# A change to a kernel

A Trainium2 kernel in Tile. Each change is traced through the code before it is run; then its result is given, and at the end why.

## The inputs

The reference program's inputs, by name, type and shape:

~~~text
L0_attn_hidden_states: float32 [16, 512, 128]
L0_attn_w_attn: float32 [384, 128]
L0_attn_b_attn: float32 [384]
L0_attn_w_proj: float32 [128, 128]
L0_attn_b_proj: float32 [128]
L0_ffn_Wg: float32 [128, 8]
L0_ffn_bg: float32 [8]
L0_ffn_W1: float32 [8, 128, 512]
L0_ffn_b1: float32 [8, 512]
L0_ffn_W2: float32 [8, 512, 128]
L0_ffn_b2: float32 [8, 128]
L1_attn_w_Q: float32 [128, 128]
L1_attn_w_K: float32 [128, 128]
L1_attn_w_V: float32 [128, 128]
L1_ffn_w_gate: float32 [352, 128]
L1_ffn_w_up: float32 [352, 128]
L1_ffn_w_down: float32 [128, 352]
~~~

## The kernel

This version passes the check below. Parts that the changes do not touch are left out, as marked.

~~~python
import math
from contextlib import ExitStack
import concourse.bass as bass
import concourse.tile as tile
from concourse import mybir
from concourse._compat import with_exitstack
F32 = mybir.dt.float32
BF16 = mybir.dt.bfloat16
I32 = mybir.dt.int32
F32R = mybir.dt.float32r
AF = mybir.ActivationFunctionType
ALU = mybir.AluOpType
AX = mybir.AxisListType
PSUM = bass.MemoryType.PSUM
P = 128
H = 16
D = 8
# ... lines 18 to 49 left out
):
    nc = tc.nc
    B, S, E = x_in.shape
    NC = S // P
    NE, _, DFF = w1.shape
    NF = DFF // P
    TS = 512
    CAP = B * S + TS
    NT = 2 * B * S // TS + NE - 1
    ROW = E + 3
    I = w_gate.shape[0]
    SCALE = float(D) ** -0.5
    cp = ctx.enter_context(tc.tile_pool(name="const", bufs=1))
    cst = cp.tile([P, C_END], F32, name="cst")
    nc.sync.dma_start(out=cst, in_=consts)
    ident = cst[:, C_ID : C_ID + P]
    xs = []
# ... lines 67 to 74 stand in the diff
    nc.scalar.dma_start(out=bqk_sb, in_=bqk)
    bv_sb = cp.tile([E, 1], F32, name="bv_sb")
    nc.scalar.dma_start(out=bv_sb, in_=bv.rearrange("o e -> e o"))
    wproj_sb = cp.tile([E, E], F32, name="wproj_sb")
    nc.scalar.dma_start(out=wproj_sb, in_=wproj)
    bproj_sb = cp.tile([1, E], F32, name="bproj_sb")
    nc.scalar.dma_start(out=bproj_sb, in_=bproj)
    wg_sb = cp.tile([E, NE], F32, name="wg_sb")
    nc.gpsimd.dma_start(out=wg_sb, in_=wg)
    bg_bc = cp.tile([P, 1, NE], F32, name="bg_bc")
    nc.gpsimd.dma_start(out=bg_bc[:, 0, :], in_=bg.partition_broadcast(P))
# ... lines 86 to 88 left out
    IC = 4
    IP = I // IC
# ... lines 91 to 97 left out
    nc.vector.tensor_copy(
        mask_bf, cst[:, C_MQ : C_MQ + P].unsqueeze(1).to_broadcast([P, 2, P])
# ... lines 100 to 109 left out
    slots = cp.tile([P, B, 2, NC], I32, name="slots")
# ... lines 111 to 115 left out
    rev = cst[:, C_REV : C_REV + NE].unsqueeze(1)
    first = cp.tile([P, NE], F32, name="first")
    nc.vector.tensor_scalar(
        first, cst[:, C_REV : C_REV + NE], -float(CAP), float(NE * CAP), ALU.mult, ALU.add
    )
    free = cp.tile([P, NE], F32, name="free")
    nc.vector.tensor_copy(free, first)
    last = {}
    def in_order(ins, queue="pe", passing=False):
        if queue in last:
            tc.add_manual_dep(
                ins.ins, last[queue].name,
                mybir.DependencyInfo(
                    mybir.DependencyClass.NoSync, mybir.DependencyReason.DATA
                ),
                reason="in_order",
            )
        if not passing:
            last[queue] = ins.ins
        return ins
    class Lane:
        def __init__(self, engine, queue):
            self.engine, self.queue = engine, queue
        def __getattr__(self, name):
            f = getattr(self.engine, name)
            def call(*args, **kw):
                ins = f(*args, **kw)
                return in_order(ins, self.queue) if self.queue in strict else ins
# ... lines 144 to 149 stand in the diff
        def stats():
            t = pool.tile([P, NC, 6], F32, tag="ln_st", name="ln_st")
            for c in range(NC):
                vec.bn_stats(t[:, c, :], xb[:, c, :])
            st["t"] = t
        def moments():
            mv = pool.tile([P, NC, 2], F32, tag="ln_mv", name="ln_mv")
            for c in range(NC):
                vec.bn_aggr(mv[:, c, :], st["t"][:, c, :])
            ve = pool.tile([P, NC], F32, tag="ln_ve", name="ln_ve")
# ... lines 160 to 166 stand in the diff
                nm, st["mv"][:, :, 0], -1.0, st["rstd"], ALU.mult, ALU.mult
            )
            st["nm"] = nm
        def apply(part):
            if part == 0:
                st["to"] = (
                    pool.tile([P, NC, E], F32, tag="xn", name="xn") if xn is None else xn()
                )
            to = st["to"]
            for c in range(NC // 2 * part, NC // 2 * (part + 1)):
                act.activation(
                    to[:, c, 0:E], xb[:, c, :], AF.Identity,
# ... lines 179 to 185 stand in the diff
        mv = pool.tile([P, NC, 2], F32, tag="ln_mv", name="ln_mv")
        for c in range(NC):
            ins = nc.vector.bn_stats(st[:, c, :], xb[:, c, :])
            if turns:
                in_order(ins, queue="dve")
        for c in range(NC):
            nc.vector.bn_aggr(mv[:, c, :], st[:, c, :])
        ve = pool.tile([P, NC], F32, tag="ln_ve", name="ln_ve")
        nc.vector.tensor_scalar(ve, mv[:, :, 1], EPS, None, ALU.add)
        rstd = pool.tile([P, NC], F32, tag="ln_rstd", name="ln_rstd")
        in_order(nc.gpsimd.tensor_tensor(rstd, ve, mhalf, ALU.pow), queue="pool")
        nm = pool.tile([P, NC], F32, tag="ln_nm", name="ln_nm")
        nc.vector.tensor_scalar(nm, mv[:, :, 0], -1.0, None, ALU.mult)
        if xn is None:
            xn = pool.tile([P, NC, E], F32, tag="xn", name="xn")
        if by_act:
            nc.vector.tensor_tensor(nm, nm, rstd, ALU.mult)
            for c in range(NC):
                nc.scalar.activation(
                    xn[:, c, 0:E], xb[:, c, :], AF.Identity,
                    bias=nm[:, c : c + 1], scale=rstd[:, c : c + 1],
                )
            return xn
        for c in range(NC):
            ins = (by or nc.gpsimd).tensor_scalar(
                xn[:, c, 0:E],
                xb[:, c, :],
                nm[:, c : c + 1],
                rstd[:, c : c + 1],
                ALU.add,
                ALU.mult,
            )
            if by is None:
                in_order(ins, queue="pool")
        return xn
    def mm(out, lhsT, rhs, start=True, stop=True):
        return in_order(nc.tensor.matmul(out, lhsT, rhs, start=start, stop=stop))
    def turn_to(out, src):
        return in_order(nc.tensor.transpose(out, src, ident))
    def transposed(pool, psum, src, tag, copy):
        ps = psum("ps_t")
        for c in range(NC):
            turn_to(ps[:, c * P : (c + 1) * P], src[:, c, 0:P])
        dst = pool.tile([P, S], F32, tag=tag, name=tag)
        copy(dst, ps)
        return dst
    def table(name, shape, dtype=F32):
        return cp.tile(shape, dtype, name=name)
    steps = table("steps", [P, 1, NT], I32)
    nc.gpsimd.iota(steps, pattern=[[0, 1], [1, NT]], base=0, channel_multiplier=0)
# ... lines 236 to 240 left out
    held = table("held", [P, NE, 1])
# ... lines 242 to 263 left out
    def plan_tiles(pool):
# ... lines 265 to 280 left out
        vec.tensor_tensor(
            past, stept.to_broadcast(wide), sofar.unsqueeze(1).to_broadcast(wide), ALU.is_ge
        )
        vec.tensor_reduce(kth, past, AX.X, ALU.add)
        vec.tensor_tensor(
            past, past, level.rearrange("p k o -> p o k").to_broadcast(wide), ALU.mult
        )
        vec.tensor_reduce(spot, past, AX.X, ALU.add)
        vec.tensor_tensor(spot, stept, spot, ALU.subtract)
        wide = [P, NT, NE]
        vec.tensor_tensor(
            has[:, 0], owned.rearrange("p e o -> p o e").to_broadcast(wide),
            kth.to_broadcast(wide), ALU.is_gt,
        )
        v = summed(has, NE, lambda u, i, j: has[:, u, :, i:j])
        vec.tensor_tensor(has[:, v], has[:, v], spot.to_broadcast(wide), ALU.is_le)
        vec.tensor_reduce(who, has[:, v], AX.X, ALU.add)
        vec.tensor_scalar(code, who[:, :, 0], -1.0, float(NE), ALU.mult, ALU.add)
        vec.tensor_tensor(
            has[:, 1 - v], rev.to_broadcast(wide), code.unsqueeze(2).to_broadcast(wide),
# ... lines 301 to 303 left out
        vec.tensor_tensor(
            mine, has[:, 1 - v], held.rearrange("p e o -> p o e").to_broadcast(wide), ALU.mult
        )
        vec.tensor_reduce(spot, mine, AX.X, ALU.add)
        vec.tensor_scalar(spot, spot, -float(TS), 0.0, ALU.add, ALU.max)
        vec.tensor_scalar(kth, kth, float(TS), None, ALU.mult)
        vec.tensor_tensor(row, kth[:, :, 0], spot[:, :, 0], ALU.min)
        vec.scalar_tensor_tensor(row, who[:, :, 0], float(CAP), row, ALU.mult, ALU.add)
        vec.tensor_copy(plan[:, 0, :], row[0:1, :])
        vec.tensor_scalar(who, who, float(NE - 1), None, ALU.min)
        vec.tensor_copy(plan[:, 1, :], who[0:1, :, 0])
    def clear(e):
        nc.sync.dma_start(
# ... lines 317 to 323 stand in the diff
            t = pool.tile([P, 2 * NC, n], dtype, tag=tag, name=tag, bufs=1)
            return t[:, 0:M, :]
        def bc(t):
            return t.to_broadcast([P, M, NE])
        revs = rev.to_broadcast([P, M, NE])
        def rows_tile(u):
            st[u] = pool.tile([P, NC, ROW], F32, tag="xg", name="xg", bufs=3)
# ... lines 331 to 356 stand in the diff
            eq = small("g_eq")
            vec.tensor_tensor(eq, p, bc(m), ALU.is_equal)
            vec.tensor_tensor(eq, eq, revs, ALU.mult)
            st["m", k], st["eq"] = m, eq
        def placed(k):
            r = small(f"g_r{k}", 1)
            vec.tensor_reduce(r, st["eq"], AX.X, ALU.max)
            oh = small(f"g_oh{k}")
            vec.tensor_tensor(oh, revs, bc(r), ALU.is_equal)
            st["r", k], st["o", k] = r, oh
        def first_of_two():
            marked(st["lg"], 1)
            placed(1)
        def second_of_two():
# ... lines 371 to 378 stand in the diff
            vec.tensor_tensor(d, st["m", 2], st["m", 1], ALU.subtract)
            act.activation(d, d, AF.Exp)
            st["both"], st["d"] = t, d
        def place():
            t = st["both"]
            ps = for_dve("ps_n")[:, 0, 0 : (M + 1) * NE]
            mm(ps[:, 0 : M * NE], tri[:, 0, :], t.rearrange("p m e -> p (m e)"), stop=False)
            p3 = ps.rearrange("p (m e) -> p m e", e=NE)
            for m in range(M):
                n = max(M - 1 - m, 1)
                mm(
                    p3[:, m + 1 : m + 1 + n, :], tri[:, 1 if m + 1 < M else 2, :],
                    t[:, m : m + 1, :].to_broadcast([P, n, NE]),
# ... lines 392 to 394 left out
        def taken():
            p3 = st["p3"]
            pos = small("g_eq")
            vec.tensor_tensor(pos, p3[:, 0:M, :], free.unsqueeze(1).to_broadcast([P, M, NE]), ALU.add)
            vec.tensor_tensor(free, pos[:, M - 1, :], p3[:, M, :], ALU.add)
            st["pos"] = pos
        def slot(k):
            o = st["o", k]
            vec.tensor_tensor(o, o, st["pos"], ALU.mult)
            r = small(f"g_at{k}", 1)
            vec.tensor_reduce(r, o, AX.X, ALU.add)
            vec.tensor_copy(
                slots[:, b0 : b0 + NG, k - 1, :], r.rearrange("p (u c) o -> p u (c o)", u=NG)
            )
        def shares():
            d = st["d"]
            w = small("g_w", 1)
            vec.tensor_scalar(w, d, 1.0, None, ALU.add)
            vec.reciprocal(w, w)
            vec.tensor_tensor(d, d, w, ALU.mult)
            st["w"] = w
        def fill(u):
            w, d = st["w"], st["d"]
            at = slice(u * NC, (u + 1) * NC)
            to = st[u]
            vec.tensor_tensor(to[:, :, E + 1 : E + 2], w[:, at], d[:, at], ALU.subtract)
            vec.tensor_copy(to[:, :, E + 2 : E + 3], d[:, at])
            vec.tensor_copy(to[:, :, E : E + 1], st["r", 1][:, at])
        def send(u, k, c):
            ins = in_order(nc.gpsimd.indirect_dma_start(
                out=x_rows[:, :],
                out_offset=bass.IndirectOffsetOnAxis(
                    ap=slots[:, b0 + u, k, c : c + 1], axis=0
                ),
                in_=st[u][:, c, :],
                in_offset=None,
            ), queue="pool", passing=True)
# ... lines 432 to 446 stand in the diff
        actx = ExitStack()
        front = actx.enter_context(tc.tile_pool(name=f"attn{layer}", bufs=2))
        pool = front
        keep = actx.enter_context(tc.tile_pool(name=f"keep{layer}", bufs=1))
        dram = actx.enter_context(
            tc.tile_pool(name=f"dram{layer}", bufs=2, space=bass.MemoryType.DRAM)
        )
        ps_s = actx.enter_context(tc.tile_pool(name=f"ps_s{layer}", bufs=2, space=PSUM))
        ring = {}
        def own_ring():
            ps_c = actx.enter_context(tc.tile_pool(name=f"ps_c{layer}", bufs=4, space=PSUM))
            ring["act"] = lambda name: ps_c.tile([P, S], F32, tag="c", name=name)
        if causal:
            own_ring()
        NP = 8
        NHF = 4
        NQK = 4
        def for_dve(name):
            return ps_s.tile([P, 2, S], F32, tag="s", name=name)
        def for_act(name):
            return ring["act"](name)
        wp = keep.tile([E, 2, E], F32, name="wp")
        def weights_turned():
            for t in range(2):
                vec.tensor_copy(
                    wp[:, t, :].rearrange("e (j d p) -> e j d p", j=2, d=D),
                    w_sb[:, t * E : (t + 1) * E].rearrange("e (j p d) -> e j d p", j=2, d=D),
                )
        if causal:
            bp = keep.tile([E, 2], F32, name="bp")
            for j in range(2):
                nc.sync.dma_start(
                    out=bp[64 * j : 64 * (j + 1), :],
                    in_=bqk[64 * j : 64 * (j + 1), :].rearrange("(p d) t -> d p t", d=D),
# ... lines 481 to 492 stand in the diff
            vec.tensor_scalar(pat, pat, -1.0, None, ALU.mult)
        zrow = dram.tile([4, 1, NC, P], F32, name="zrow", tag="zrow", bufs=1)
        nc.sync.dma_start(
            out=zrow[:, 0], in_=zeros[0:4, :, 0:P].to_broadcast([4, NC, P])
        )
        qs, ks, vas = [], [], []
        def strips(n):
            q = keep.tile([P, NHF, S], F32R, name=f"q{n}")
            in_order(nc.gpsimd.memset(q.bitcast(F32), 0.0), queue="pool")
            k = keep.tile([P, NHF, S], F32R, name=f"k{n}")
            vec.tensor_copy(
                k.rearrange("p n s -> p (n s)"), pat.to_broadcast([P, NHF * S])
            )
            qs.append(q)
            ks.append(k)
        def value_columns(n):
            va = keep.tile([P, NC, H, 32], F32, name=f"va{n}")
            in_order(nc.gpsimd.memset(va, 0.0), queue="pool")
            in_order(nc.gpsimd.memset(va[:, :, :, D : D + 1], 1.0), queue="pool")
# ... lines 512 to 517 stand in the diff
            def norm():
                st["xn"] = layernorm(front, b, turns=True)
            def turn():
                st["xnT"] = transposed(front, for_act, st["xn"], "xnT", act.copy)
            def split(t):
                if causal:
                    if t == 0:
                        st["ps"] = for_dve("ps_qk")
                    ps = st["ps"][:, t, :]
                else:
                    ps = for_act("ps_qk")
                mm(ps, wp[:, t, :], st["xnT"])
                hi = front.tile([P, S], F32R, tag="hi", name=f"hi{t}")
                lo = front.tile([P, S], F32R, tag="lo", name=f"lo{t}")
                st["split", t] = ps, hi, lo
                if causal:
                    return
                full = front.tile([P, S], F32, tag="full", name=f"full{t}", bufs=1)
                nc.scalar.copy(full, ps)
                nc.scalar.copy(hi, ps)
                in_order(
                    nc.gpsimd.tensor_tensor(lo, full, hi.bitcast(F32), ALU.subtract),
                    queue="pool",
# ... lines 541 to 545 left out
            def low(t):
                ps, hi, lo = st["split", t]
                vec.scalar_tensor_tensor(
                    lo, ps, bp[:, t : t + 1], hi.bitcast(F32), ALU.add, ALU.subtract
                )
                parted(t)
            def parted(t):
                parts = []
                for u, part in enumerate(st["split", t][1:]):
                    d = dram.tile([P, S], F32, tag=f"d{t}{u}", name=f"d{t}{u}")
                    nc.sync.dma_start(out=d, in_=part.bitcast(F32))
                    parts.append(d.rearrange("(a p) n -> a p n", p=NP))
                st[t] = parts
            def spread(hf):
                n = (2 * b + hf) % NQK
                cols = slice(NHF * hf, NHF * (hf + 1))
                for dst, parts, order in ((qs[n], st[0], (0, 0, 1, 1)), (ks[n], st[1], (0, 1, 0, 1))):
                    for c in range(4):
                        ins = nc.sync.dma_start(
                            out=dst[c::D].bitcast(F32), in_=parts[order[c]][:, cols, :]
                        )
                if b < 2 and causal:
                    in_order(ins, queue="sp")
                nc.sync.dma_start(out=qs[n][SM::SM_STEP].bitcast(F32), in_=zrow.rearrange("l o c p -> l o (c p)").to_broadcast([4, NHF, S]))
# ... lines 570 to 600 stand in the diff
            )
        def strip(j):
            return slice(64 * j, 64 * (j + 1))
        def row_max(b, g, c, pairs):
            hv = halves[b, g // 2]
            n = (c + 1) * P if causal else S
            ps = for_dve("ps_max")
            p0 = 2 * (g % 2) + pairs[0]
            m = len(pairs)
            for u in range(m):
                for j in range(2):
                    r = strip(j)
                    mm(
                        ps[:, j, u * n : (u + 1) * n],
                        hv["q"][r, p0 + u, c * P : (c + 1) * P], hv["k"][r, p0 + u, 0:n],
                        start=u == 0, stop=not causal,
                    )
            s4 = ps[:, :, 0 : m * n].rearrange("p j (u n) -> p j u n", u=m)
            if causal:
                for j in range(2):
                    mm(s4[:, j, :, n - P : n], ident_bf, mask_bf[:, 0:m, :], start=False)
            in_order(
                nc.vector.tensor_reduce(hv["mx"][:, c, :, p0 : p0 + m], s4, AX.X, ALU.max),
                queue="dve",
            )
        def part_max(b, hf):
            hv = halves[b, hf]
            ml = front.tile([P, NC, 2, 2, NHF], F32R, tag="ml", name="ml")
            vec.tensor_copy(ml[:, :, :, 0, :], hv["mx"])
            vec.tensor_tensor(
                ml[:, :, :, 1, :], hv["mx"], ml[:, :, :, 0, :].bitcast(F32), ALU.subtract
            )
            hv["ml"] = ml
        def put_max(b, hf):
            hv = halves[b, hf]
            ml = hv.pop("ml")
            ps = for_act("ps_mx")
            flat = ml.rearrange("p c j l n -> p c (j l n)").bitcast(F32)
            R = 4 * NHF
            for c in range(NC):
                turn_to(ps[0:R, c * P : (c + 1) * P], flat[:, c, :])
# ... lines 642 to 647 left out
        def main_parts(b, g):
            hv = halves[b, g // 2]
            va = state[b]["va"]
            pts = {}
            acc = {}
            def score(kc, pairs):
# ... lines 654 to 665 left out
                for j, ps in enumerate(tiles):
                    pt = pool.tile([P, S], F32, tag="pt", name="pt", bufs=12)
                    act.activation(pt[:, 0 : m * n], ps[:, 0 : m * n], AF.Exp, scale=SCALE)
                    if causal:
                        head = pt[:, 0 : m * n].rearrange("p (u n) -> p u n", u=m)[:, :, 0:P]
                        in_order(
# ... lines 672 to 675 left out
                            queue="pool",
# ... lines 677 to 679 left out
            def attend(kc):
                if kc == 0:
                    acc[0] = for_act("ps_av")
                av = acc[0]
                q0 = kc * P if causal else 0
                for i in range(2):
                    for j in range(2):
                        s = 2 * j + i
                        mm(
                            av[32 * s : 32 * (s + 1), q0:S],
                            va[:, kc, NP * j + 2 * g + i, :],
                            pts.pop((kc, i, j)),
                            start=kc == 0, stop=kc == NC - 1,
                        )
            def leave():
                t = pool.tile([P, S], F32, tag="av_sb", name="av_sb")
                act.copy(t, acc.pop(0))
                return t
            return score, attend, leave
        def divide(b, g, t):
            st = state[b]
            if g == 0:
                st["at"] = pool.tile([P, NC, E], F32, tag="at", name="at")
            ps = for_dve("ps_d")[:, 0, :]
            for c in range(NC):
                cols = slice(c * P, (c + 1) * P)
                turn_to(ps[:, cols], t[:, cols])
            p3 = ps.rearrange("p (n k) -> p n k", k=32)
            rec = pool.tile([P, NC * 4, 1], F32, tag="rec", name="rec")
            vec.reciprocal(rec, p3[:, :, D : D + 1])
            at = st["at"].rearrange("p c (j n d) -> p (c j) (n d)", j=2, d=D)
            vec.tensor_tensor(
                at[:, :, 2 * D * g : 2 * D * (g + 1)].rearrange("p m (i d) -> p m i d", d=D),
                p3[:, :, 0:D].rearrange("p (m i) d -> p m i d", i=2),
                rec.rearrange("p (m i) o -> p m i o", i=2).to_broadcast([P, NC * 2, 2, D]),
                ALU.mult,
            )
        def turn_back(b):
            if causal:
                state[b]["aT"] = transposed(pool, for_act, state[b]["at"], "aT", act.copy)
        def finish(b):
            at = state[b]["at"]
# ... lines 722 to 732 stand in the diff
                ), queue="pool")
            del state[b]
        LEAD = 3
        G = 4
        groups = [(b, g) for b in range(B) for g in range(G)]
        def parts(blocks):
            return [(0, 1)] if causal and 2 * blocks * P <= S else [(0,), (1,)]
        def max_steps(n):
# ... lines 741 to 747 left out
        def max_done(n, step=None):
            if n < len(groups) and n % 2 == 1:
                at = groups[n][0], (n % G) // 2
                if step is None:
                    part_max(*at)
                    put_max(*at)
                else:
                    soon.setdefault(step, []).append(lambda: part_max(*at))
                    later.setdefault(step, []).append(lambda: put_max(*at))
        soon, later, last_of = {}, {}, {}
        ahead = {}
        if causal:
            pro = {b: prologue(b) for b in range(3)}
# ... lines 761 to 789 stand in the diff
                for fs in max_steps(n):
                    for f in fs:
                        f()
                if n == 2:
                    value_columns(2)
                    run(2, "stats", "moments")
                max_done(n)
            for b in range(2, B):
                if b not in pro:
# ... lines 799 to 808 stand in the diff
        else:
            for b in range(2, B):
                later.setdefault(NC * (G * b - 6) - 8, []).append(lambda b=b: collect(front, b))
            hooks = {}
            def between(i, part, f):
                def run(misc):
                    ring["act"] = misc
                    f()
                hooks.setdefault((i, part), []).append(run)
            def start(b, i):
                norm, turn, q, k, first, values, second = prologue(b)
                between(i, 2, lambda: collect(front, b))
                between(i + 3, 0, norm)
                for m, f in enumerate((turn, q, k, first)):
                    between(i + 4 + m // 2, 2 * (m % 2), f)
                return values, second
            for b in range(B):
                between(2 + 2 * b, 0, lambda b=b: places_back(front, b))
            between(0, 2, weights_turned)
            between(0, 2, pattern)
            for n in range(3):
                between(1 + n, 2, lambda n=n: strips(n))
            between(4, 2, lambda: value_columns(0))
            values, second = start(0, NE - 1)
            between(NE + 5, 0, values)
            between(NE + 5, 2, second)
# ... lines 835 to 839 left out
            values, second = start(1, 2 * NE - 1)
            moe(hooks)
            pool = actx.enter_context(tc.tile_pool(name="scores", bufs=2))
            keep = actx.enter_context(tc.tile_pool(name="keep", bufs=1))
            own_ring()
            value_columns(1)
            strips(3)
            value_columns(2)
            ahead[1], ahead[2] = values, second
        behind, left = [], []
        gate = {}
        def gate_after(b, step):
# ... lines 852 to 884 stand in the diff
                    if b == B - 2:
# ... lines 886 to 892 stand in the diff
        for n, (b, g) in enumerate(groups):
            nxt = n + LEAD
            if not causal and nxt % G == 1 and nxt // G + 1 < B:
                *first, second = prologue(nxt // G + 1)
                for m, f in enumerate(first):
                    ahead[NC * n + m] = f
                ahead[NC * (n + 2)] = second
            steps = max_steps(nxt)
            score, attend, leave = main_parts(b, g)
            for kc in range(NC):
                now = NC * n + kc
                maxima = steps.pop(0) if steps else []
                scores = [lambda u=u: score(kc, u) for u in parts(NC - kc)]
                for f in soon.pop(now, []):
                    f()
                if maxima:
                    maxima.pop(0)()
                scores.pop(0)()
                if now in ahead:
                    ahead.pop(now)()
                if kc == 2 and left:
                    bb, gg, t = left.pop(0)
# ... lines 915 to 923 stand in the diff
                    f()
                for f in last_of.pop(now, []):
                    f()
                while behind:
                    behind.pop(0)()
                behind.append(lambda kc=kc, f=attend: f(kc))
            behind.append(lambda b=b, g=g, f=leave: left.append((b, g, f())))
            max_done(nxt, NC * (n + 1))
        while behind:
            behind.pop(0)()
        for bb, gg, t in left:
            divide(bb, gg, t)
            if gg == G - 1:
                turn_back(bb)
                finish(bb)
                if causal:
                    gate_after(bb, NC * len(groups))
        for step in sorted({*soon, *later, *last_of}):
            for when in (soon, later, last_of):
# ... lines 943 to 947 left out
    def quantized(pool, src, parts, n, dst, width=None, bufs=None):
# ... lines 949 to 959 left out
        nc.vector.tensor_reduce(mx, blocks(src), AX.X, ALU.max, apply_absolute_value=True)
        sc = small("q_sc")
        nc.vector.tensor_scalar(sc, mx, 1.0 / 6.0, 1e-12, ALU.mult, ALU.max)
# ... lines 963 to 979 left out
    def places_back(pool, b):
# ... lines 981 to 1022 left out
        at = pool.tile(few, F32, tag="pb_at", name="pb_at", bufs=1)
# ... lines 1024 to 1039 left out
    def moe(hooks):
# ... lines 1041 to 1047 left out
        tiles = {}
        def load(i):
            at = nc.sync.value_load(
# ... lines 1051 to 1108 left out
        def ffn_weights():
            parts_ = {}
            def lead(name, w):
                raw = pool.tile([IP, IC, E], F32, tag="raw_w", name="raw_w", bufs=1)
# ... lines 1113 to 1130 left out
            def trail():
                raw = pool.tile([E, I], F32, tag="raw_w", name="raw_d", bufs=1)
# ... lines 1133 to 1172 left out
    def gated_ffn():
        fctx = ExitStack()
        pool = fctx.enter_context(tc.tile_pool(name="ffn", bufs=2))
        ps_g = fctx.enter_context(tc.tile_pool(name="ps_gu", bufs=2, space=PSUM))
        ps_m = fctx.enter_context(tc.tile_pool(name="ps_mf", bufs=3, space=PSUM))
        ps_o = fctx.enter_context(tc.tile_pool(name="ps_of", bufs=1, space=PSUM))
        def misc(name):
            return ps_m.tile([P, S], F32, tag="m", name=name)
        st = {}
        def enter(b):
            xn = layernorm(pool, b, by_act=True)
# ... lines 1184 to 1190 left out
        def hidden(b):
            xqT = transposed(pool, misc, st[b], "xqT", nc.scalar.copy)
            h = pool.tile([P, NC, I], F32, tag="hid", name="hid", bufs=3)
            for c in range(NC):
                cols = slice(c * P, (c + 1) * P)
# ... lines 1196 to 1205 left out
        def leave(b):
# ... lines 1207 to 1214 left out
            for c in range(NC):
                cols = slice(c * P, (c + 1) * P)
# ... lines 1217 to 1221 left out
            xf = xs[b].rearrange("p c e -> p (c e)")
# ... lines 1223 to 1250 left out
def kernel(**inputs):
# ... lines 1252 to 1256 left out
    E = x.shape[-1]
# ... lines 1258 to 1282 left out
    for name, a in host.items():
        a = np.ascontiguousarray(a)
        arrays[f"in_{name}_dram"] = a
        args.append(
            nc.dram_tensor(
# ... lines 1288 to 1290 left out
    args.append(nc.dram_tensor("out_0_dram", x.shape, F32, kind="ExternalOutput").ap())
# ... lines 1292 to 1295 left out
~~~

## The check

Each version is built for the chip and then run in the instruction-level simulator with its race detector on. The run must end, and the outputs must be finite and agree with the reference within bounds. A version can fail by a data race, a semaphore race, a deadlock, NaN or inf, wrong values, a read of memory that it has not written, or a refusal by the build. The simulator fills memory that was never written with NaN and refuses most reads of bytes that still belong to an earlier tile. Tile gives a tile its slot at its first write; tiles of one tag take their slots in the order in which the code first writes them, while other ready work may be reordered; a deadlock over slots is found when the kernel is built. The race detector takes semaphore waits and drains, with what follows from them, as order. Queue order serves between TensorE's matmuls and transposes, except in the row-tile case below; on another engine it does not order a compute instruction's write after an earlier compute instruction's read, whatever the distance. It also counts as data races, when nothing orders them, two engines on one PSUM bank and 32-partition quadrant, reads included; two matmuls from different row tiles of one tiling mode into one bank and quadrant; and two Pool instructions in which different Q7 cores both read or both write the same 16 partitions, the cores being counted from each operand's start partition. A wait on an engine's compute instruction covers its earlier compute instructions. Most reads of SBUF or PSUM bytes last written under another tensor's name are refused, padding included.

## Change 1, to the kernel above

~~~diff
--- before.py
+++ after.py
@@ -67,8 +67,7 @@
     xs = [cp.tile([P, NC, E], F32, name=f"x{b}") for b in range(B)]
     def fetch(b):
         return nc.sync.dma_start(out=xs[b], in_=x_in[b].rearrange("(c p) e -> p c e", p=P))
-    for b in range(2):
-        fetch(b)
+    fetch(0)
     wqkv_sb = cp.tile([E, 3 * E], F32, name="wqkv_sb")
     nc.scalar.dma_start(out=wqkv_sb, in_=wqkv)
     bqk_sb = cp.tile([E, 2], F32, name="bqk_sb")
@@ -144,6 +143,7 @@
             return call
     strict = set()
     vec, act = Lane(nc.vector, "dve"), Lane(nc.scalar, "act")
+    gps = Lane(nc.gpsimd, "pool")
     def layernorm_steps(pool, b, xn=None):
         xb = xs[b]
         st = {}
@@ -160,7 +160,23 @@
             vec.tensor_scalar(ve, mv[:, :, 1], EPS, None, ALU.add)
             rstd = pool.tile([P, NC], F32, tag="ln_rstd", name="ln_rstd")
             in_order(nc.gpsimd.tensor_tensor(rstd, ve, mhalf, ALU.pow), queue="pool")
-            st["mv"], st["rstd"] = mv, rstd
+            st["mv"], st["rstd"], st["ve"] = mv, rstd, ve
+        def spread_of(tag):
+            std = pool.tile([P, NC], F32, tag=tag, name=tag)
+            in_order(nc.gpsimd.tensor_tensor(std, st["ve"], st["rstd"], ALU.mult), queue="pool")
+            st["std"] = std
+        def negate():
+            nm = pool.tile([P, NC], F32, tag="ln_nm", name="ln_nm")
+            vec.tensor_scalar(nm, st["mv"][:, :, 0], -1.0, None, ALU.mult)
+            st["nm"] = nm
+        def apply_all():
+            to = pool.tile([P, NC, E], F32, tag="xn", name="xn")
+            for c in range(NC):
+                in_order(nc.gpsimd.tensor_scalar(
+                    to[:, c, :], xb[:, c, :], st["nm"][:, c : c + 1], st["rstd"][:, c : c + 1],
+                    ALU.add, ALU.mult,
+                ), queue="pool")
+            st["to"] = to
         def shift():
             nm = pool.tile([P, NC], F32, tag="ln_nm", name="ln_nm")
             vec.scalar_tensor_tensor(
@@ -179,7 +195,10 @@
                     bias=st["nm"][:, c : c + 1], scale=st["rstd"][:, c : c + 1],
                 )
             return to
-        return stats, moments, shift, lambda: apply(0), lambda: apply(1)
+        return dict(
+            stats=stats, moments=moments, shift=shift, apply0=lambda: apply(0),
+            apply1=lambda: apply(1), spread_of=spread_of, negate=negate, apply_all=apply_all,
+        ), st
     def layernorm(pool, b, xn=None, by_act=False, by=None, turns=False):
         xb = xs[b]
         st = pool.tile([P, NC, 6], F32, tag="ln_st", name="ln_st")
@@ -317,7 +336,7 @@
             out=rows_of(x_rows, slice(e * CAP, e * CAP + TS)),
             in_=zeros.to_broadcast([P, TS // P, ROW]),
         )
-    def gate_steps(pool, for_act, for_dve, b0, NG):
+    def gate_steps(pool, for_dve, b0, NG, bias_gate):
         M = NG * NC
         st = {}
         def small(tag, n=NE, dtype=F32):
@@ -331,26 +350,13 @@
             return st[u]
         def norm(u):
             return layernorm_steps(pool, b0 + u, lambda: rows_tile(u))
-        def turned(u):
-            st["xnT"] = transposed(pool, for_act, st[u], "xnT", act.copy)
-        def logits(u, part):
-            xnT = st["xnT"]
-            if u == 0 and part == 0:
+        def logits(u, lane, rstd, raw):
+            if u == 0:
                 st["lg"] = small("g_lg")
-            if part == 0:
-                st["ps"] = for_dve("ps_g")[:, 0, 0 : NC * NE]
-            for c in range(NC // 2 * part, NC // 2 * (part + 1)):
-                mm(
-                    st["ps"][:, c * NE : (c + 1) * NE], xnT[:, c * P : (c + 1) * P], wg_sb,
-                    start=c == 0, stop=c == NC - 1,
-                )
-        def logits_out(u):
-            vec.tensor_tensor(
-                st["lg"][:, u * NC : (u + 1) * NC, :],
-                st.pop("ps").rearrange("p (c e) -> p c e", e=NE),
-                bg_bc.to_broadcast([P, NC, NE]),
-                ALU.add,
-            )
+            lg = st["lg"][:, u * NC : (u + 1) * NC, :]
+            lane.tensor_tensor(lg, raw, bias_gate.to_broadcast([P, NC, NE]), ALU.add)
+            lane.tensor_tensor(lg, lg, rstd.unsqueeze(2).to_broadcast([P, NC, NE]), ALU.mult)
+            lane.tensor_tensor(lg, lg, bg_bc.to_broadcast([P, NC, NE]), ALU.add)
         def marked(p, k):
             m = small(f"g_m{k}", 1)
             vec.tensor_reduce(m, p, AX.X, ALU.max)
@@ -371,8 +377,9 @@
             lg = st["lg"]
             vec.scalar_tensor_tensor(lg, st["o", 1], MASKED, lg, ALU.mult, ALU.add)
             marked(lg, 2)
+        def second_placed():
+            placed(2)
         def both():
-            placed(2)
             t = small("g_both", dtype=BF16)
             vec.tensor_tensor(t, st["o", 1], st["o", 2], ALU.add)
             d = small("g_d", 1)
@@ -432,15 +439,15 @@
             tc.declare_no_dep(ins.ins, group="sent", reason="other rows")
             tc.add_to_no_dep_group("sent", ins.ins)
         return dict(
-            norm=norm, turned=turned, logits=logits, logits_out=logits_out, send=send,
-            first_of_two=first_of_two, second_of_two=second_of_two, both=both, place=place,
+            norm=norm, logits=logits, send=send, first_of_two=first_of_two,
+            second_of_two=second_of_two, second_placed=second_placed, both=both, place=place,
             taken=taken, slot=slot, shares=shares, fill=fill,
         )
     SM, SM_STEP = 4, 32
     def attention(layer):
         causal = layer == 0
         if causal:
-            strict.update(("dve", "act"))
+            strict.update(("dve", "act", "pool"))
         else:
             strict.clear()
         w_sb = wqkv_sb if causal else w1q_sb
@@ -481,12 +488,37 @@
                 )
             bv_bc = keep.tile([E, P], F32, name="bv_bc")
             b_bc = keep.tile([P, 1, E], F32, name="b_bc")
-            def bias_rows():
+            EG = E + NE
+            wv = keep.tile([E, EG], F32, name="wv")
+            wo = keep.tile([E, EG], F32, name="wo")
+            bias_gate = keep.tile([P, 1, NE], F32, name="bias_gate")
+            def turned_square(src, name):
+                ps = for_dve("ps_w")[:, 0, 0:P]
+                turn_to(ps, src)
+                t = front.tile([P, S], F32, tag="xnT", name=name)[:, 0:P]
+                vec.tensor_copy(t, ps)
+                return t
+            def gate_weights():
+                mean = front.tile([P, S], F32, tag="xnT", name="mean")[:, 0:P]
+                vec.memset(mean, 1.0 / E)
+                ps = for_dve("ps_w")[:, 0, 0:NE]
+                mm(ps, mean, wg_sb)
+                vec.tensor_tensor(wv[:, E:EG], wg_sb, ps, ALU.subtract)
+                vec.tensor_copy(wv[:, 0:E], w_sb[:, 2 * E : 3 * E])
+            def projection_weights():
                 vec.tensor_copy(bv_bc, bv_sb.to_broadcast([E, P]))
                 ps = for_dve("ps_b")[:, 0, 0:P]
                 mm(ps, bv_bc, wproj_sb, stop=False)
                 mm(ps, ones, bproj_sb, start=False)
                 vec.tensor_copy(b_bc[:, 0, :], ps)
+                vec.tensor_copy(wo[:, 0:E], wproj_sb)
+                for lhs, to in (
+                    (turned_square(wproj_sb, "wprojT"), wo[:, E:EG]),
+                    (turned_square(b_bc[:, 0, :], "b_T"), bias_gate[:, 0, :]),
+                ):
+                    ps = for_dve("ps_w")[:, 0, 0:NE]
+                    mm(ps, lhs, wv[:, E:EG])
+                    vec.tensor_copy(to, ps)
         pat = keep.tile([P, 1], F32, name="pat")
         def pattern():
             vec.tensor_reduce(pat, ident[:, SM::SM_STEP], AX.X, ALU.add)
@@ -512,6 +544,7 @@
             vas.append(va)
         NV = 3
         state = {}
+        raws = {}
         halves = {}
         def prologue(b):
             st = {}
@@ -570,31 +603,59 @@
                 mx = front.tile([P, NC, 2, NHF], F32, tag="mx", name="mx", bufs=3)
                 halves[b, hf] = dict(q=qs[n], k=ks[n], mx=mx)
             def values():
-                ps = for_act("ps_v")
+                va = vas[b % NV]
+                state[b] = dict(va=va)
+                if not causal:
+                    ps = for_act("ps_v")
+                    for c in range(NC):
+                        cols = slice(c * P, (c + 1) * P)
+                        mm(ps[:, cols], st["xnT"][:, cols], w_sb[:, 2 * E : 3 * E])
+                    act.copy(
+                        va.rearrange("p c h d -> p (c h) d")[:, :, 0:D],
+                        ps.rearrange("p (n d) -> p n d", d=D),
+                    )
+                    return
+                ps = for_dve("ps_v")
                 for c in range(NC):
-                    cols = slice(c * P, (c + 1) * P)
-                    mm(ps[:, cols], st["xnT"][:, cols], w_sb[:, 2 * E : 3 * E])
-                va = vas[b % NV]
-                act.copy(
-                    va.rearrange("p c h d -> p (c h) d")[:, :, 0:D],
-                    ps.rearrange("p (n d) -> p n d", d=D),
+                    mm(ps[:, c // 2, EG * (c % 2) : EG * (c % 2 + 1)],
+                       st["xnT"][:, c * P : (c + 1) * P], wv)
+                p4 = ps[:, :, 0 : 2 * EG].rearrange("p b (c e) -> p b c e", e=EG)
+                for u in range(2):
+                    act.copy(
+                        va[:, 2 * u : 2 * u + 2, :, 0:D],
+                        p4[:, u, :, 0:E].rearrange("p c (h d) -> p c h d", d=D),
+                    )
+                raw = front.tile([P, NC, NE], F32, tag="raw", name="raw", bufs=4)
+                vec.tensor_tensor(
+                    raw.rearrange("p (b c) e -> p b c e", b=2), p4[:, :, :, E:EG],
+                    ln["std"].rearrange("p (b c o) -> p b c o", b=2, o=1)
+                    .to_broadcast([P, 2, NC // 2, NE]),
+                    ALU.mult,
                 )
-                state[b] = dict(va=va)
+                state[b]["raw"] = raw
             if causal:
-                stats, moments, shift, apply0, apply1 = layernorm_steps(front, b)
-                def applied():
-                    st["xn"] = apply1()
+                steps, ln = layernorm_steps(front, b)
+                def moments():
+                    steps["moments"]()
+                    steps["spread_of"]("ln_sd")
+                    steps["negate"]()
+                def turn_it():
+                    st["xn"] = ln["to"]
+                    turn()
                 def biased():
                     in_order(nc.gpsimd.tensor_tensor(
                         xs[b], xs[b], b_bc.to_broadcast([P, NC, E]), ALU.add
                     ), queue="pool")
+                def first_moments():
+                    steps["moments"]()
+                    steps["shift"]()
                 return dict(
-                    stats=stats, moments=moments, shift=shift, apply0=apply0, apply1=applied,
-                    turn=turn, biased=biased,
+                    stats=steps["stats"], moments=moments, apply=steps["apply_all"],
+                    first_moments=first_moments, apply0=steps["apply0"], apply1=steps["apply1"],
+                    spread=lambda: steps["spread_of"]("ln_sd"), turn=turn_it, biased=biased,
                     both=lambda: (split(0), split(1), high(0), high(1)),
                     low=lambda: (low(0), low(1)),
-                    first=lambda: spread(0), values=values,
-                    second=lambda: spread(1),
+                    first=lambda: spread(0), values=values, second=lambda: spread(1),
                 )
             return norm, turn, lambda: split(0), lambda: split(1), lambda: spread(0), values, (
                 lambda: spread(1)
@@ -722,11 +783,17 @@
             xf = xs[b].rearrange("p c e -> p (c e)")
             if causal:
                 aT = state[b]["aT"]
-                ps = for_dve("ps_o")[:, 0, :]
+                ps = for_dve("ps_o")
                 for c in range(NC):
-                    cols = slice(c * P, (c + 1) * P)
-                    mm(ps[:, cols], aT[:, cols], wproj_sb)
-                vec.tensor_tensor(xf, xf, ps, ALU.add)
+                    mm(ps[:, c // 2, EG * (c % 2) : EG * (c % 2 + 1)],
+                       aT[:, c * P : (c + 1) * P], wo)
+                p4 = ps[:, :, 0 : 2 * EG].rearrange("p b (c e) -> p b c e", e=EG)
+                x4 = xs[b].rearrange("p (b c) e -> p b c e", b=2)
+                vec.tensor_tensor(x4, x4, p4[:, :, :, 0:E], ALU.add)
+                raw = state[b]["raw"]
+                raws[b] = raw
+                r4 = raw.rearrange("p (b c) e -> p b c e", b=2)
+                vec.tensor_tensor(r4, r4, p4[:, :, :, E:EG], ALU.add)
             else:
                 in_order(nc.gpsimd.tensor_tensor(
                     xf, xf, at.rearrange("p c e -> p (c e)"), ALU.add
@@ -761,29 +828,33 @@
             def run(b, *names):
                 for name in names:
                     pro[b][name]()
-            run(0, "stats", "moments")
+            run(0, "stats", "first_moments")
+            fetch(1)
             weights_turned()
-            run(0, "shift", "apply0", "apply1", "turn", "both")
+            run(0, "apply0", "apply1", "turn", "both")
             pattern()
             strips(0)
-            run(1, "stats", "moments")
+            run(1, "stats", "first_moments")
             run(0, "low", "first")
-            bias_rows()
-            run(1, "shift", "apply0", "apply1", "turn", "both")
+            strips(1)
+            run(1, "apply0", "apply1", "turn", "both")
             value_columns(0)
-            strips(1)
-            run(0, "values", "second")
+            gate_weights()
+            run(0, "spread", "values", "second")
             run(1, "low")
-            run(0, "biased")
             strips(2)
             run(1, "first")
             value_columns(1)
-            run(1, "values", "biased")
+            run(1, "spread", "values")
             strips(3)
             run(1, "second")
+            projection_weights()
+            run(0, "biased")
+            run(1, "biased")
             in_order(fetch(2), queue="sp")
             for b in range(3, B):
-                later.setdefault(NC * G * (b - 2) - 14, []).append(lambda b=b: fetch(b))
+                at = max(NC * G * (b - 2) - 20, 0)
+                later.setdefault(at, []).append(lambda b=b: fetch(b))
             for e in range(NE + 1):
                 later.setdefault(6 + 2 * e, []).append(lambda e=e: clear(e))
             for n in range(LEAD):
@@ -799,10 +870,10 @@
                     pro[b] = prologue(b)
                 T = NC * G * (b - 2)
                 for name, at, when in (
-                    ("stats", -5, last_of), ("moments", -1, last_of), ("shift", 1, later),
-                    ("apply0", 1, last_of), ("apply1", 2, last_of), ("biased", 4, later),
-                    ("turn", 5, later), ("both", 7, later), ("low", 7, last_of),
-                    ("first", 9, later), ("values", 10, later), ("second", 16, later),
+                    ("stats", -13, later), ("moments", -9, later), ("apply", 2, later),
+                    ("biased", 3, later), ("turn", 6, later), ("values", 7, later),
+                    ("both", 10, last_of), ("low", 11, soon), ("first", 13, later),
+                    ("second", 16, later),
                 ):
                     if T + at >= 0:
                         when.setdefault(T + at, []).append(pro[b][name])
@@ -852,33 +923,35 @@
             ng = 2 if b < B - 2 else 1
             u = b % ng
             if u == 0:
-                gate[0] = gate_steps(pool, for_act, for_dve, b, ng)
+                gate[0] = gate_steps(pool, for_dve, b, ng, bias_gate)
             f = gate[0]
-            stats, moments, shift, apply0, apply1 = f["norm"](u)
+            norm, ln = f["norm"](u)
+            lane = gps if ng == 2 else vec
             if ng == 2:
                 steps = (
-                    (1, 2), (2, 2), (4, 1), (4, 2), (5, 2), (7, 1), (8, 2), (9, 2), (10, 0),
-                    (10, 1), (11, 1), (12, 1), (13, 1), (14, 0), (14, 1), (15, 1), (15, 1),
+                    (1, 1), (2, 1), (3, 1), (4, 1), (9, 1), (10, 1), (9, 1), (10, 1), (11, 1),
+                    (12, 1), (13, 1), (14, 0), (16, 1), (18, 1), (20, 1), (21, 1), (21, 1),
                 )
             else:
                 steps = (
-                    (1, 2), (2, 1), (3, 1), (3, 2), (3, 2), (5, 1), (6, 1), (6, 2), (7, 0),
-                    (7, 1), (8, 1), (8, 1), (9, 1), (10, 0), (10, 1), (10, 2), (10, 2),
+                    (1, 1), (1, 1), (3, 1), (3, 1), (3, 2), (4, 2), (4, 1), (5, 1), (6, 1),
+                    (6, 1), (7, 1), (8, 0), (7, 1), (8, 1), (8, 2), (7, 1),
                 )
             todo = [
-                stats, moments, shift, apply0, apply1, lambda: f["turned"](u),
-                lambda: f["logits"](u, 0), lambda: f["logits"](u, 1), lambda: f["logits_out"](u),
+                norm["stats"], norm["moments"],
+                lambda: f["logits"](u, lane, ln["rstd"], raws.pop(b)),
+                norm["shift"], norm["apply0"], norm["apply1"],
             ]
             if u == ng - 1:
                 todo += [
-                    f["first_of_two"], f["second_of_two"], f["both"], f["place"], f["taken"],
-                    lambda: f["slot"](1), lambda: f["slot"](2), f["shares"],
+                    f["first_of_two"], f["second_of_two"], f["second_placed"], f["both"],
+                    f["place"], f["taken"], f["shares"], lambda: f["slot"](1),
+                    lambda: f["slot"](2),
                 ]
+                todo += [lambda v=v: f["fill"](v) for v in range(ng)]
             todo = list(zip(steps, todo))
             if u == ng - 1:
-                d = steps[-1][0]
-                for v in range(ng):
-                    todo.append(((d + 3 * v, 2), lambda v=v: f["fill"](v)))
+                d = max(steps)[0]
                 rows = [(v, k, c) for v in range(ng) for k in range(2) for c in range(NC)]
                 for m, r in enumerate(rows):
                     at = d + 1 + m
@@ -886,7 +959,7 @@
                         at = NC * len(groups) - step + (3 if m >= len(rows) // 2 else 0)
                     todo.append(((at, 1), lambda r=r: f["send"](*r)))
                 if b == B - 1:
-                    todo.append(((d + 1, 2), lambda: plan_tiles(pool)))
+                    todo.append(((d, 2), lambda: plan_tiles(pool)))
             whens = soon, later, last_of
             for (d, w), run in todo:
                 whens[w].setdefault(step + d, []).append(run)
@@ -915,9 +988,10 @@
                     divide(bb, gg, t)
                     if gg == G - 1:
                         later.setdefault(now + 1, []).append(lambda bb=bb: turn_back(bb))
-                        later.setdefault(now + 2, []).append(lambda bb=bb: finish(bb))
+                        at = now + (3 if causal else 2)
+                        later.setdefault(at, []).append(lambda bb=bb: finish(bb))
                         if causal:
-                            gate_after(bb, now + 2)
+                            gate_after(bb, at)
                 for f in later.pop(now, []):
                     f()
                 for f in maxima + scores:
~~~

### Trace

1. Hunks in order.
- Fetch: only x0 at the start; x1 later.
- Lane `gps` is added on queue "pool".
- `layernorm_steps`: keeps `ve`; adds `spread_of` (tag ln_sd), `negate`, `apply_all` (tag xn, Pool); returns a dict and `st`.
- `gate_steps`: the transpose and gate matmuls go; `logits` uses `raw`, `rstd`, `bias_gate`.
- `placed(2)` becomes its own step `second_placed`.
- "pool" becomes strict in layer 0.
- New keep tiles `wv`, `wo` [E, E+NE] and `bias_gate`; `turned_square` and `gate_weights` take `front` tiles of tag "xnT" and PSUM tiles of tag "s".
- `values`: `ps_v` moves from `for_act` to `for_dve`; new tile `raw` (bufs=4).
- `finish`: projection by `wo` into two banks, then x and `raw` are added to.
- Prologue sequence and step offsets change.
- `gate_after` has new step tables; causal `finish` moves to now+3.

2. Algebra of the new gate. `mean` is 1/E everywhere, so `mm(ps, mean, wg_sb)` gives column means, and `wv[:, E:EG]` holds Wg with zero column sums (C). `raw` is xn @ C times std, where std = ve * rstd = sqrt(var + EPS), which equals x @ C. `finish` adds aT.T @ (wproj @ C): lhsT is the transpose of wproj, so the product is wproj @ C. The `b_bc` rows are identical, so `bias_gate` is b @ C on each partition. Scaling by rstd and adding bg gives the old logits. The values hold up.

3. PSUM shape of `ps_v` and `ps_o`. The tile is [P, 2, S]; chunks c = 0, 1 go to half 0, and c = 2, 3 to half 1, at columns 0 and EG. With EG = 128 + NE, two chunks stay inside 512 columns unless NE exceeds 128. Each chunk is one complete start/stop matmul. The second `first_mm` clears bits but not data, as the Trainium skill's PSUM page states, so the first chunk survives.

4. Pool legality. `spread_of`, `apply_all` and the `gps` logits take `ve`, `rstd`, `raw`, `bias_gate`, `bg_bc`, xs, all in SBUF. `raw` is written by DVE from PSUM, so no Pool operand is in PSUM.

5. Does `gate_weights` get its "xnT" slot? The pool is `front = ... tile_pool(name=f"attn{layer}", bufs=2)`, and `turn` is `transposed(front, for_act, st["xn"], "xnT", act.copy)`, whose tile is `pool.tile([P, S], F32, tag=tag, name=tag)` with no `bufs`. Tag "xnT" therefore has two slots. First trips:
- `run(0, "apply0", "apply1", "turn", "both")`: batch 0's xnT is first written, slot 0. `split(0)` and `split(1)` read it. It still has a reader to come: `st["xnT"][:, c * P : (c + 1) * P]` in `values`.
- `run(1, "apply0", "apply1", "turn", "both")`: batch 1's xnT is first written, slot 1. Its last reader is batch 1's `values`.
- `value_columns(0)`: no "xnT".
- `gate_weights()`: `mean = front.tile([P, S], F32, tag="xnT", name="mean")[:, 0:P]`, then `vec.memset(mean, 1.0 / E)`. This is the third tile of the tag, first written while both slots are occupied.
- `run(0, "spread", "values", "second")`: only now come batch 0's `values` matmuls.

6. Can a slot come free without `mean`? Slot 0 needs batch 0's `values` matmuls to finish. They are `mm(..., st["xnT"][...], wv)` and read all EG columns of `wv`. `wv[:, E:EG]` is written by `vec.tensor_tensor(wv[:, E:EG], wg_sb, ps, ALU.subtract)`, which reads `ps` from `mm(ps, mean, wg_sb)`, which reads `mean`. The cycle is: memset(mean) waits for release of xnT(0), which waits for values(0), which waits for `wv`, then the mean matmul, then memset(mean).

7. Does slot 1 offer a way out? Its tile is released after batch 1's `values`, which also reads `wv`. In addition every `mm` goes through `in_order` on "pe", so that matmul follows the mean matmul. The same cycle closes. Were the slots handed out in another order, both occupants still depend on `mean`.

8. Could the memset be done before batch 1's transpose copy? Tiles of one tag are first written in code order, so `mean` stays third. "dve" is strict as well. The old code had no such allocation: `bias_rows` used keep tiles and PSUM only, and the old `values` read `w_sb`, loaded by DMA.

9. `projection_weights` also uses tag "xnT" for `wprojT` and `b_T`, but after both `values`, when both slots can be released. `wprojT` is read after `b_T` is written (the tuple is built first), so two slots are needed and two are there. This place closes.

10. PSUM tag "s" in the prologue. `ps_qk` of batch 0 is released by `low` of batch 0. `ps_qk` of batch 1 is held until `run(1, "low")`, after `gate_weights` and `values(0)`. Those take one slot at a time from the free pool, so the other slot suffices.

11. Gate tags have `bufs=1`. For the last pair, with B-3 starting at step s: `first_of_two` of B-2 runs at s+16+4 = s+20 and writes a new `g_r1`. The pair's `fill` at (21, 1), that is s+21, still reads `st["r", 1]`. Both are on strict "dve". The new write waits for a release by a copy that the DVE order puts behind it. This is a second cycle over slots. The old `fill` steps, 15 and 18, came before its s+23.

12. Other `gate_after` counts: 6 + 9 + 2 = 17 entries for the pair and 6 + 9 + 1 = 16 for the single, matching both tables. `taken` comes before `slot(1)` in each, and `shares` before `fill`.

13. Weighing. The cycle on "xnT" is met first, in the layer-0 prologue, and holds on every schedule, since both slots depend on `mean` through data. The `g_r1` cycle is of the same kind and later. Neither is a race or a value fault. The forecast is that the build should report a deadlock over slots.

Verdict before the run: it deadlocks (chance of passing: 3 in 100).

### Result

The version deadlocked.

~~~text
DeadlockException: Deadlock detected!
Tile mean_278 (needed by I-279, InstMemset from kernel.py::141) is waiting for a slot of tag 'xnT' of pool 'attn0' (bufs=2); all of that tag's slots are held by xnT_197, xnT_264.
If the tiles on a line above must be live at the same time, raise bufs= for their tag or give some of them another tag.
  line 1366, in kernel: with tile.TileContext(nc) as tc:
~~~

## Trying a fix

Step 5 found this: mean_278 is the third tile of tag 'xnT', xnT_197 and xnT_264 are batches 0 and 1, I-279 is its memset. Building `wv` before batch 1's transpose supplies a slot without memory. Step 11's `g_r1` cycle is mended by an earlier `fill`.

~~~diff
--- before.py
+++ after.py
@@ -838,7 +838,7 @@
             run(0, "low", "first")
             strips(1)
+            gate_weights()
             run(1, "apply0", "apply1", "turn", "both")
             value_columns(0)
-            gate_weights()
             run(0, "spread", "values", "second")
             run(1, "low")
@@ -931,5 +931,5 @@
                 steps = (
                     (1, 1), (2, 1), (3, 1), (4, 1), (9, 1), (10, 1), (9, 1), (10, 1), (11, 1),
-                    (12, 1), (13, 1), (14, 0), (16, 1), (18, 1), (20, 1), (21, 1), (21, 1),
+                    (12, 1), (13, 1), (14, 0), (16, 1), (18, 1), (20, 1), (19, 1), (19, 1),
                 )
             else:
~~~

With batch 0's tile in one slot, `mean` takes the other and leaves it after its matmul, before batch 1 needs it. The pair's `fill` at s+19 precedes the new `g_r1` at s+20. Then `d` is 20, so sends begin at s+21, after `slot(2)`. No memory is added. What remains is a fault hidden behind the deadlock: a race, or a slot in a left-out part. Passing is likelier than not. Chance of passing: 72 in 100.

The patched version passed the check.

The pass confirms the cure for "xnT": the build completes and the check finds no later fault, though the patched version was not run on a chip. Nothing of the change is lost. In the in-order PE queue, batch 1's transposes now follow the gate weights' matmul, and the pair's sends begin one step earlier. The `fill` hunk was never run alone, so the `g_r1` cycle it guards against is argued from the code, not shown.

## Why change 1 failed

A tile takes its slot at its first write, and tiles of one tag are first written in code order; both come from the check's description. So the code order of the prologue decides. Before the change `values` read `w_sb`, loaded by DMA, and `bias_rows` drew no "xnT" tile, so neither holder waited on a third tile.

The same rule governs `g_r1`, with one slot: its last read has to precede the next first write, which the old steps ensured.

On a chip. The build stops while the instructions are being ordered, so no program exists and nothing reaches a chip.

The trace in hindsight. The forecast was right. Steps 5 to 7 decided it, and they hold: no release of an "xnT" slot could come before `mean` was written.

Step 2 rests partly on left-out lines for `mhalf`, and step 10 on left-out parts of `high`.

Step 11 named a second cycle, which the failing run did not reach.

To carry over. When a change adds a scratch tile under an existing tag, count the tiles of that tag still live at its first write. If they hold all the slots, check that at least one can be released without waiting, through data or a fixed queue order, on that write. When step tables shift, check the last read of each tile, in its fixed queue order, against the first write that needs its slot; with bufs=1 that is the next tile of the tag.
